# A change to a kernel

A Trainium2 kernel in raw Bass. Each change is traced through the code before it is run; then its result is given, and at the end why.

## The inputs

The reference program's inputs, by name, type and shape:

~~~text
L0_attn_x: float32 [8, 1024, 128]
L0_attn_ln_w: float32 [128]
L0_attn_ln_b: float32 [128]
L0_attn_in_proj_w: float32 [128, 800]
L0_attn_conv_w: float32 [512, 4]
L0_attn_conv_b: float32 [512]
L0_attn_dt_bias: float32 [32]
L0_attn_A_log: float32 [32]
L0_attn_D_skip: float32 [32]
L0_attn_rms_w: float32 [256]
L0_attn_out_proj_w: float32 [256, 128]
L0_attn_mlp_w1: float32 [128, 512]
L0_attn_mlp_b1: float32 [512]
L0_attn_mlp_w2: float32 [512, 128]
L0_attn_mlp_b2: float32 [128]
L0_ffn_Wr: float32 [128, 8]
L0_ffn_br: float32 [8]
L0_ffn_W1: float32 [8, 128, 512]
L0_ffn_b1: float32 [8, 512]
L0_ffn_W2: float32 [8, 512, 128]
L0_ffn_b2: float32 [8, 128]
~~~

## The kernel

This version passes the check below. Parts that the changes do not touch are left out, as marked.

~~~python
from contextlib import ExitStack
import concourse.bass as bass
from concourse import mybir
F32 = mybir.dt.float32
BF16 = mybir.dt.bfloat16
I32 = mybir.dt.int32
U32 = mybir.dt.uint32
ALU = mybir.AluOpType
ACT = mybir.ActivationFunctionType
AX = mybir.AxisListType
P = 128
SEQS, LEN, D = 8, 1024, 128
STEPS = LEN // P
TILES = SEQS * STEPS
TOKENS = SEQS * LEN
HEADS, HD, INNER, STATE = 32, 8, 256, 128
# ... lines 17 to 20 left out
CHUNK = 64
# ... lines 22 to 35 left out
def need(eng, sem, t, back=0):
    value = t + 1 - back
    if not isinstance(value, int) or value > 0:
        eng.wait_ge(sem, value)
carrier = [None]
def need_apart(eng, sem, t, back=0):
    need(eng, sem, t, back)
# ... lines 43 to 60 left out
def build(nc, x, ln_w, ln_b, in_proj_w, conv_w, conv_b, dt_bias, A_log, D_skip, rms_w, out_proj_w,
# ... lines 62 to 65 left out
    with ExitStack() as ctx:
# ... lines 67 to 71 left out
        def sem(name):
            s = nc.alloc_semaphore(name=name)
            stage_sems.append(s)
            return s
# ... lines 76 to 82 left out
        causal = sb("causal", [P, P])
# ... lines 84 to 126 left out
        minus_m, mr = sb("minus_m", [P, TILES]), sb("mean_rstd", [P, TILES])
        with ExitStack() as st:
# ... lines 129 to 134 left out
            QUARTERS = STEPS // 2
            QT = TILES // QUARTERS
            QC = QT * HEADS
            LOADS, FIRST, CONVS = 10, 5, 3
            WARM = 9
            xall = sbt("n_x", [P, TILES, D])
            hn = sbt("n_hn", [P, 2, SEQS, D])
            hc = sbt("n_hc", [P, SEQS - ONACT, D])
            stats = sbt("n_stats", [P, TILES, 6])
            sd2, scale2, sd1, shift2 = (sbt("n_" + n, [P, TILES]) for n in ("sd2", "scale2", "sd1", "shift2"))
            raws = sbt("n_raws", [P, 2, 512])
            eps2 = sbt("n_eps2", [P, 1])
            warm = sbt("n_warm", [P, 1])
            wo = sbt("n_wo", [P, 2, D])
            rmsw = sbt("n_rmsw", [P, 2])
            dtb = sbt("n_dtb", [P, HEADS])
            alog, expa, aneg = (sbt("n_" + n, [P, HEADS]) for n in ("alog", "expa", "aneg"))
            pT = [pst(f"n_pT{k}", [P, 2, 512]) for k in range(2)]
            pR, pX = pst("n_pR", [P, 512]), pst("n_pX", [P, 512])
            pE = [pst(f"n_pE{k}", [P, 512]) for k in range(2)]
            pC = [pE[0][:, :], pE[1][:, :], pT[0][:, 0, :], pT[0][:, 1, :]]
            pG = [[pT[1][:, 0, :], pT[1][:, 1, :], pR[:, :], pX[:, :]], pC]
            s_x = [sem(f"n_x{g}") for g in range(STEPS)]
            (loaded, s_first, s_zrow, s_mask, s_ident, s_ones, s_masks, s_eps, s_stat, s_agg, s_root, s_sc, s_sh, s_hna, s_hc, s_hnp,
             s_turn, s_aff, s_halo, s_raw, s_raws, s_back, s_rawr, s_min, s_exp, s_ln, s_a, s_neg, s_dt, s_da, s_pc, s_post, s_pre,
             s_pg, s_gap, s_fin, s_all, s_fold) = (
                 sem("n_" + n) for n in (
                     "loaded", "first", "zrow", "mask", "ident", "ones", "masks", "eps", "stat", "agg", "root", "sc", "sh", "hna", "hc",
                     "hnp", "turn", "aff", "halo", "raw", "raws", "back", "rawr", "min", "exp", "ln", "a", "neg", "dt", "da", "pc", "post",
                     "pre", "pg", "gap", "fin", "all", "fold"))
            s_convs, s_pu, s_whole, s_shifted = (sem("n_" + n) for n in ("convs", "pu", "whole", "shifted"))
            x_v = x.rearrange("b (s p) d -> s p b d", p=P)
# ... lines 167 to 173 stand in the diff
            def flat(f, q):
                return f[:, QT * q:QT * (q + 1), :].rearrange("p t h -> p (t h)")
            def flat_all(f):
                return f.rearrange("p t h -> p (t h)")
            @block.sync
            def _(sp):
                for g in range(STEPS):
                    sp.dma_start(xall[:, group(g), :], x_v[g]).then_inc(s_x[g], 16)
                for dst, src in ((w_in[:, :], in_proj_w[:, INNER:INNER + CONV]),
                                 (tap_w[:, :, :], conv_w.rearrange("(m p) k -> p m k", p=P)),
                                 (tap_b[:, :], conv_b.rearrange("(m p) -> p m", p=P))):
                    sp.dma_start(dst, src).then_inc(s_convs, 16)
                loads = [(wo[:, :, :], out_proj_w.rearrange("(c p) d -> p c d", p=P)),
                         (rmsw[:, :], rms_w.rearrange("(c p) -> p c", p=P)),
                         (dskip[:, :], D_skip.partition_broadcast(P)),
                         (w_z[:, :], in_proj_w[:, 0:INNER]),
                         (b1_col[:, :], mlp_b1.rearrange("(c p) -> p c", p=P)),
                         (brow[:, :], br.partition_broadcast(P)),
                         (b2row[:, :], mlp_b2.partition_broadcast(P)),
                         (w_m1[:, :], mlp_w1),
                         (w_m2[:, :, :], mlp_w2.rearrange("(c p) d -> p c d", p=P)),
                         (w_r[:, :], Wr)]
                assert len(loads) == LOADS
                for dst, src in loads:
                    sp.dma_start(dst, src).then_inc(loaded, 16)
                zeros = choice.rearrange("(n p r) d -> n p (r d)", p=P, r=8)
                sp.wait_ge(s_zrow, 1)
                for n in range(2 * TOKENS // (8 * P)):
                    sp.dma_start(zeros[n], zrow[:, :]).then_inc(filled, 16)
                sp.wait_ge(loaded, 16 * LOADS)
                need(sp, s_dt, QUARTERS - 1)
                sp.dma_start(decays[0], flat_all(dt)).then_inc(spilled, 16)
# ... lines 206 to 208 left out
            def _(g_):
# ... lines 210 to 216 left out
                g_.memset(causal[:, :], 1.0).then_inc(s_mask, 1)
# ... lines 218 to 237 left out
                def apply(g):
                    t = slice(SEQS * g + ONACT, SEQS * (g + 1))
                    wide = [P, SEQS - ONACT, D]
                    need(g_, s_agg, g)
                    need(g_, s_hnp, g, 1)
                    g_.tensor_tensor(hc[:, :, :], xall[:, t, :], mv[:, t, 0:1].broadcast_to(wide), ALU.subtract).then_inc(s_hc, 1)
                    need(g_, s_sc, g)
                    need(g_, s_hc, g)
                    need(g_, s_turn, g, 2)
                    g_.tensor_tensor(hn[:, g % 2, ONACT:SEQS, :], hc[:, :, :], scale2[:, t].unsqueeze(2).broadcast_to(wide),
                                     ALU.mult).then_inc(s_hnp, 1)
                def halo(g):
                    need(g_, s_aff, g)
                    g_.tensor_copy(xT[:, group(g + 1), 0:HALO], xT[:, group(g), P:XBLK]).then_inc(s_halo, 1)
                for g in range(STEPS):
                    apply(g)
                    if g >= 3:
                        halo(g - 3)
                for c in range(P // CHUNK):
                    part = causal[:, CHUNK * c:CHUNK * (c + 1)]
                    keep(part, CHUNK * c, 1, -1)
                    keep(part, -CHUNK * c, 0, 1)
                halo(STEPS - 3)
                halo(STEPS - 2)
            @block.tensor
            def _(pe):
                def idle(count):
                    for _ in range(count):
                        pe.matmul(pE[1][:, :], ones[:, :], zrow[:, 0:512], start=True, stop=True)
                def turn(g):
                    need(pe, s_hna, g)
                    need(pe, s_hnp, g)
                    need(pe, s_aff, g, 2)
                    for b in range(SEQS):
                        i = pe.transpose(pT[g % 2][:, b // 4, P * (b % 4):P * (b % 4 + 1)], hn[:, g % 2, b, :], ident[:, :])
                    i.then_inc(s_turn, 1)
# ... lines 274 to 279 stand in the diff
                    need(pe, s_raws, q, 1)
                    for c in range(4):
                        t = QT * q + 4 * c
                        i = pe.matmul(pR[HEADS * c:HEADS * (c + 1), :], w_dt[:, :], xT[:, t:t + 4, HALO:XBLK], start=True, stop=True)
                    i.then_inc(s_raw, 1)
                def back(q):
                    need(pe, s_raws, q)
                    need(pe, s_rawr, q, 1)
                    by_tile = pX[:, :].rearrange("p (c j h) -> p j c h", c=4, h=HEADS)
                    for j in range(4):
                        i = pe.transpose(by_tile[:, j], raws[:, q % 2, P * j:P * (j + 1)], ident[:, :])
                    i.then_inc(s_back, 1)
# ... lines 292 to 298 stand in the diff
                def gaps(h):
                    c0, c1, c2 = 2 * QC * h, 2 * QC * h + QC, 2 * QC * h + 2 * QC
                    da_all = flat_all(da)
                    def rows_of(r, a0, a1, bank, at, first):
                        r = slice(32 * r, 32 * (r + 1))
                        return pe.matmul(pG[h][bank][:, at:at + a1 - a0], ones[r, :], da_all[r, a0:a1], start=first, stop=not first,
                                         skip_group_check=True)
                    rows_of(0, c0, c1, 0, 0, True)
                    rows_of(1, c0, c1, 1, 0, True)
                    rows_of(2, c1, c2, 2, 0, True)
                    rows_of(3, c1 - QC // 2, c2 - QC // 2, 3, 0, True).then_inc(s_pg, 1)
                    pe.wait_ge(s_pg, 2 * h + 1)
                    rows_of(0, c1, c2, 3, 0, False)
                    rows_of(1, c1, c2, 2, 0, False)
                    rows_of(2, c0, c1, 1, 0, False)
                    if h:
                        i = rows_of(3, c0 - QC // 2, c1 - QC // 2, 0, 0, False)
                    else:
                        i = rows_of(3, 0, QC // 2, 0, QC // 2, False)
                    i.then_inc(s_pg, 1)
                pe.wait_ge(s_ones, 1)
                pe.wait_ge(s_zrow, 1)
                idle(WARM)
                pe.wait_ge(s_first, 16 * FIRST)
                pe.wait_ge(s_ident, 1)
                for g in range(STEPS):
                    if 3 <= g < 7:
                        project_first(g - 3)
                    turn(g)
                    if g >= 2 and g % 2 == 0:
                        raw(g // 2 - 1)
                    if g >= 3 and g % 2:
# ... lines 331 to 343 left out
            def _(a):
# ... lines 345 to 356 left out
                    a.activation(sd2[:, group(g)], mv[:, group(g), 1], ACT.Sqrt, bias=eps2[:, 0:1], scale=1.0 + EPS).then_inc(s_root, 1)
                def apply(g):
                    need(a, s_sh, g)
                    need(a, s_turn, g, 2)
                    for b in range(ONACT):
                        t = SEQS * g + b
                        i = a.activation(hn[:, g % 2, b, :], xall[:, t, :], ACT.Identity, bias=shift2[:, t:t + 1], scale=scale2[:, t:t + 1])
                    i.then_inc(s_hna, 1)
                def affine(g):
                    need(a, s_turn, g)
                    for h in range(2):
                        t = SEQS * g + 4 * h
                        i = a.activation(xT[:, t:t + 4, HALO:XBLK], pT[g % 2][:, h, :].rearrange("p (t c) -> p t c", c=P),
                                         ACT.Identity, bias=lnb[:, 0:1], scale=lnw[:, 0:1])
                    i.then_inc(s_aff, 1)
                def whole_tap(m):
                    need(a, s_pu, m)
                    a.activation(first_pair(cv[:, 0, m, :]), first_pair(first_u(m)), ACT.Identity,
                                 bias=tap_b[:, m:m + 1], scale=tap_w[:, m, TAPS - 1:TAPS]).then_inc(s_whole, 1)
                def kept(q):
                    need(a, s_raw, q)
                    need(a, s_back, q, 2)
                    a.activation(raws[:, q % 2, :], pR[:, :], ACT.Copy).then_inc(s_raws, 1)
                def exp(q):
                    need(a, s_min, q)
                    a.activation(flat(work, q), flat(work, q), ACT.Exp).then_inc(s_exp, 1)
                def ln(q):
                    need(a, s_exp, q)
                    a.activation(flat(work, q), flat(work, q), ACT.Ln, bias=1.0).then_inc(s_ln, 1)
                def powers(q):
                    need(a, s_pc, q)
                    a.activation(flat(pre, q), pC[q], ACT.Exp, scale=-1.0).then_inc(s_pre, 1)
# ... lines 389 to 398 stand in the diff
                        a.wait_ge(s_first, 16 * FIRST)
                    if g >= 2:
                        affine(g - 2)
                    if g >= 4 and g % 2 == 0:
# ... lines 403 to 408 stand in the diff
                exp(0)
                exp(1)
                affine(STEPS - 1)
                exp(2)
                kept(QUARTERS - 1)
                exp(3)
                for q in range(QUARTERS):
                    ln(q)
                for q in range(QUARTERS):
                    powers(q)
                for h in range(2):
                    a.wait_ge(s_pg, 2 * h + 2)
                    for dst, q, bank in ((gapA, 2 * h, 0), (gapB, 2 * h, 1), (gapB, 2 * h + 1, 2), (gapA, 2 * h + 1, 3)):
                        a.activation(flat(dst, q), pG[h][bank], ACT.Exp).then_inc(s_gap, 1)
            @block.vector
            def _(v):
                def statistics(g):
                    v.wait_ge(s_x[g], 16)
                    for b in range(SEQS):
                        i = v.bn_stats(stats[:, SEQS * g + b, :], xall[:, SEQS * g + b, :])
                    i.then_inc(s_stat, 1)
                def moments(g):
                    need(v, s_stat, g)
                    for b in range(SEQS):
                        i = v.bn_aggr(mv[:, SEQS * g + b, :], stats[:, SEQS * g + b, :])
                    i.then_inc(s_agg, 1)
                def invert(g):
                    need(v, s_root, g)
                    v.reciprocal(scale2[:, group(g)], sd2[:, group(g)]).then_inc(s_sc, 1)
                def shift(g):
                    need(v, s_sc, g)
                    need(v, s_agg, g)
                    v.scalar_tensor_tensor(out=shift2[:, group(g)], in0=mv[:, group(g), 0], scalar=-1.0, in1=scale2[:, group(g)],
                                           op0=ALU.mult, op1=ALU.mult).then_inc(s_sh, 1)
                def biased(q):
                    need(v, s_back, q)
                    v.tensor_tensor(dt[:, QT * q:QT * (q + 1), :], pX[:, :].rearrange("p (b h) -> p b h", h=HEADS),
                                    dtb[:, :].unsqueeze(1).broadcast_to([P, QT, HEADS]), ALU.add).then_inc(s_rawr, 1)
                def lesser(q):
                    need(v, s_rawr, q)
# ... lines 449 to 455 stand in the diff
                        for m in (m0, m0 + 1):
                            if by > 1:
                                v.wait_ge(s_shifted, k - 1)
                            to = first_pair(cv[:, 0, m, :])[:, :, by:P]
                            v.scalar_tensor_tensor(out=to, in0=first_pair(first_u(m))[:, :, 0:P - by], scalar=tap_w[:, m, tap:tap + 1], in1=to,
                                                   op0=ALU.mult, op1=ALU.add).then_inc(s_shifted, 1)
                            k += 1
                def decay(q):
                    need(v, s_ln, q)
                    v.scalar_tensor_tensor(out=flat(dt, q), in0=flat(dt, q), scalar=0.0, in1=flat(work, q),
                                           op0=ALU.max, op1=ALU.add).then_inc(s_dt, 1)
                    need(v, s_dt, q)
                    v.tensor_tensor(da[:, QT * q:QT * (q + 1), :], dt[:, QT * q:QT * (q + 1), :],
                                    aneg[:, :].unsqueeze(1).broadcast_to([P, QT, HEADS]), ALU.mult).then_inc(s_da, 1)
                def weighted(q):
                    need(v, s_pre, q)
                    v.tensor_tensor(flat(pre, q), flat(pre, q), flat(dt, q), ALU.mult).then_inc(s_fin, 1)
                for g in range(STEPS):
                    statistics(g)
                    if g >= 1:
                        invert(g - 1)
                    moments(g)
                    if g >= 1:
                        shift(g - 1)
                    if g == 6:
                        v.wait_ge(s_first, 16 * FIRST)
                        biased(0)
                    if g == 7:
                        lesser(0)
                invert(STEPS - 1)
                shift(STEPS - 1)
# ... lines 487 to 509 left out
        with ExitStack() as st:
            st.callback(stage_over)
            G2 = 2
            PAIRS = TILES // G2
            W = G2 * P
            WI = G2 * INNER
            BACK = SEQS // G2
            def sbt(name, shape, dt=F32):
                return st.enter_context(nc.sbuf_tensor(name, shape, dt))
            def pst(name, shape=[P, 512]):
                return st.enter_context(nc.psum_tensor(name, shape, F32))
            bs = sbt("s_bs", [P, 2, W])
            cs = sbt("s_cs", [P, 3, W])
            xt = sbt("s_xt", [P, 2, WI])
            bt = sbt("s_bt", [P, 2, W])
            xa = sbt("s_xa", [P, 3, WI])
            dx = sbt("s_dx", [P, 4, WI])
            gm = sbt("s_gm", [P, 3, W])
            sa = sbt("s_sa", [P, 3, WI])
            sB = sbt("s_sb", [P, 2, WI])
            y1 = sbt("s_y1", [P, 2, WI])
            y2 = sbt("s_y2", [P, WI])
            zs = sbt("s_zs", [P, 2, WI])
            yg = sbt("s_yg", [P, 2, WI])
            sq = sbt("s_sq", [P, G2, INNER])
            yt = sbt("s_yt", [P, 2, WI])
            extremes = sbt("s_extremes", [P, 8])
            extreme = sbt("s_extreme", [P, 2])
            farther = sbt("s_farther", [P, 1])
            inverse = sbt("s_inverse", [P, 1])
            farthest = sbt("s_farthest", [P, 1])
            pU = [pst("s_pU0"), pst("s_pU1")]
            pS = [pst("s_pSa"), pst("s_pSb")]
            pTr, pG, pY, pO = (pst("s_" + n) for n in ("pTr", "pG", "pY", "pO"))
            (s_ptx, s_ptb, s_xt, s_bt, s_bs, s_cs, s_pg, s_gm, s_xa, s_dx, s_ps, s_sa, s_ua, s_sb, s_st, s_py, s_y1,
             s_y2, s_pz, s_zs, s_yg, s_sq, s_pyt, s_yt, s_po, s_o) = (sem("s_" + n) for n in (
                 "ptx", "ptb", "xt", "bt", "bs", "cs", "pg", "gm", "xa", "dx", "ps", "sa", "ua", "sb", "st", "py", "y1",
                 "y2", "pz", "zs", "yg", "sq", "pyt", "yt", "po", "o"))
# ... lines 548 to 554 stand in the diff
                    for lag, stage in stages:
                        if 0 <= i - lag < PAIRS:
                            stage(i - lag)
            def heads(ap):
                return ap.rearrange("p (h c) -> p h c", c=HD)
            def spread(f, p):
                return f[:, G2 * p:G2 * (p + 1), :].rearrange("p t h -> p (t h)").unsqueeze(2).broadcast_to([P, G2 * HEADS, HD])
            def columns(m):
                return pU[m % 2][:, 0:G2 * XBLK].rearrange("p (t c) -> p t c", c=XBLK)
            def by_tile(ap):
                return ap.rearrange("p (t c) -> p t c", t=G2)
            def mine(p):
                q = G2 * (p % BACK)
                return state[:, q:q + G2, :].rearrange("p t c -> p (t c)")
            @block.sync
            def _(sp):
                sp.dma_start(x_first[:, :, :], x.rearrange("b (s p) d -> s p b d", p=P)[0]).then_inc(s_xf, 16)
            @block.gpsimd
            def _(g):
                def carry_a(p):
                    need(g, s_py, p, 3)
                    need(g, s_ua, p, 3)
                    need(g, s_st, p, BACK)
                    g.tensor_tensor(heads(sa[:, p % 3, :]), heads(mine(p)), spread(gapA, p), ALU.mult).then_inc(s_sa, 1)
                def scale(p):
                    need(g, s_xt, p)
                    need(g, s_py, p, 3)
                    g.tensor_tensor(heads(xa[:, p % 3, :]), heads(xt[:, p % 2, :]), spread(pre, p), ALU.mult).then_inc(s_xa, 1)
                def skip(p):
                    need(g, s_y2, p, 4)
                    g.tensor_tensor(dx[:, p % 4, :].rearrange("p (t h c) -> p t h c", t=G2, c=HD),
                                    xt[:, p % 2, :].rearrange("p (t h c) -> p t h c", t=G2, c=HD),
                                    dskip[:, :].unsqueeze(1).unsqueeze(3).broadcast_to([P, G2, HEADS, HD]), ALU.mult).then_inc(s_dx, 1)
                def gated(p):
                    need(g, s_y1, p)
                    need(g, s_dx, p)
                    need(g, s_yg, p, 1)
                    g.tensor_tensor(y2[:, :], y1[:, p % 2, :], dx[:, p % 4, :], ALU.add).then_inc(s_y2, 1)
                    need(g, s_y2, p)
                    need(g, s_zs, p)
# ... lines 595 to 600 stand in the diff
                staged([(1, carry_a), (1, scale), (3, gated), (1, skip)])
            @block.tensor
            def _(pe):
                def project(m):
                    def stage(p):
                        if p == 0:
                            return
                        if m < 2:
                            need(pe, s_tap[3][m + 2], p, 2)
                        else:
                            need(pe, s_tap[3][m - 2], p, 1)
                        pe.matmul(pU[m % 2][:, 0:G2 * XBLK], w_in[:, P * m:P * (m + 1)],
                                  xT[:, G2 * p:G2 * (p + 1), :].rearrange("p t c -> p (t c)"), start=True, stop=True).then_inc(s_u[m], 1)
                    return stage
                def turn_x(p):
                    need(pe, s_bt, p, 1)
                    need(pe, s_tap[3][0], p, 1)
                    need(pe, s_tap[3][1], p, 1)
                    for t in range(G2):
                        for m in range(2):
                            i = pe.transpose(pTr[:, INNER * t + P * m:INNER * t + P * (m + 1)], cv[:, p % 2, m, P * t:P * (t + 1)], ident[:, :])
                    i.then_inc(s_ptx, 1)
                def turn_b(p):
                    need(pe, s_xt, p)
                    need(pe, s_tap[3][2], p, 1)
                    for t in range(G2):
                        i = pe.transpose(pTr[:, P * t:P * (t + 1)], cv[:, p % 2, 2, P * t:P * (t + 1)], ident[:, :])
                    i.then_inc(s_ptb, 1)
                def gram(p):
                    need(pe, s_bs, p)
# ... lines 631 to 638 stand in the diff
                    for t in range(G2):
                        i = pe.matmul(pG[:, INNER * t:INNER * (t + 1)], xT[:, G2 * p + t, HALO:XBLK], w_z[:, :], start=True, stop=True)
                    i.then_inc(s_pz, 1)
                def states(p):
                    need(pe, s_bt, p)
                    need(pe, s_xa, p)
                    need(pe, s_st, p, 1)
                    for t in range(G2):
                        for c in range(2):
                            r = slice(CHUNK * c, CHUNK * (c + 1))
                            i = pe.matmul(pS[c][:, INNER * t:INNER * (t + 1)], bt[r, p % 2, P * t:P * (t + 1)],
                                          xa[r, p % 3, INNER * t:INNER * (t + 1)], start=True, stop=True)
                    i.then_inc(s_ps, 1)
                def outputs(p):
                    need(pe, s_gm, p)
                    need(pe, s_y1, p, 1)
                    for t in range(G2):
                        n = slice(INNER * t, INNER * (t + 1))
                        pe.matmul(pY[:, n], gm[:, p % 3, P * t:P * (t + 1)], xa[:, p % 3, n], start=(t == 0), stop=False,
                                  skip_group_check=True)
                    need(pe, s_sa, p)
                    need(pe, s_sb, p)
                    for t in range(G2):
                        n = slice(INNER * t, INNER * (t + 1))
                        for c, carried in enumerate((sa[:, p % 3, n], sB[:, p % 2, n])):
                            r = slice(CHUNK * c, CHUNK * (c + 1))
                            i = pe.matmul(pY[r, n], cs[:, p % 3, P * t + CHUNK * c:P * t + CHUNK * (c + 1)], carried, start=False, stop=True,
                                          skip_group_check=True)
                    i.then_inc(s_py, 1)
                def turn_out(p):
                    need(pe, s_yg, p)
                    need(pe, s_o, p, 1)
                    for c in range(2 * G2):
                        i = pe.transpose(pO[:, P * c:P * (c + 1)], yg[:, p % 2, P * c:P * (c + 1)], ident[:, :])
                    i.then_inc(s_pyt, 1)
                def out_project(p):
                    need(pe, s_yt, p)
                    for t in range(G2):
# ... lines 677 to 686 left out
            def _(a):
                def first_tap(m):
                    def stage(p):
# ... lines 690 to 699 left out
                        a.activation(by_tile(cv[:, p % 2, m, :]), columns(m)[:, :, 0:P], ACT.Identity,
                                     bias=tap_b[:, m:m + 1], scale=tap_w[:, m, 0:1]).then_inc(s_tap[0][m], 1)
                    return stage
                def silu_b(p):
                    need(a, s_tap[3][2], p, 1)
                    need(a, s_pg, p, 2)
                    a.activation(bs[:, p % 2, :], cv[:, p % 2, 2, :], ACT.Silu).then_inc(s_bs, 1)
                def silu_c(p):
                    need(a, s_tap[3][3], p, 1)
                    need(a, s_py, p, 3)
                    a.activation(cs[:, p % 3, :], cv[:, p % 2, 3, :], ACT.Silu).then_inc(s_cs, 1)
# ... lines 711 to 715 left out
                def silu_bt(p):
                    need(a, s_ptb, p)
                    need(a, s_ps, p, 2)
                    a.activation(bt[:, p % 2, :], pTr[:, 0:W], ACT.Silu).then_inc(s_bt, 1)
                def silu_z(p):
                    need(a, s_pz, p)
                    need(a, s_yg, p, 2)
                    a.activation(zs[:, p % 2, :], pG[:, 0:WI], ACT.Silu).then_inc(s_zs, 1)
# ... lines 724 to 727 left out
                def squares(p):
                    for t in range(G2):
                        need(a, s_sq, G2 * p + t, G2)
                        a.activation(sq[:, t, :], yg[:, p % 2, INNER * t:INNER * (t + 1)], ACT.Square,
                                     accum_out=ssq[:, G2 * p + t:G2 * p + t + 1]).then_inc(s_sq, 1)
                def projected(p):
                    need(a, s_po, p)
                    if p == 0:
                        a.wait_ge(spilled, 32)
                    a.activation(proj[:, G2 * p:G2 * (p + 1), :].rearrange("p t d -> p (t d)"), pO[:, 0:W], ACT.Copy).then_inc(s_o, 1)
                def residual_first(p):
                    q = p - PAIRS + FRONT
                    if q < 0:
                        return
                    if q == 0:
                        a.wait_ge(s_xf, 16)
                        a.wait_ge(s_mm, 1)
                    for i in range(2):
                        t = 2 * q + i
                        a.activation(res[:, q, i, :], x_first[:, t, :], ACT.Identity, bias=minus_m[:, t:t + 1], scale=rstd[:, t:t + 1])
                staged([(0, first_tap(0)), (0, first_tap(1)), (1, silu_b), (1, silu_c), (5, projected), (1, silu_x), (0, first_tap(2)),
                        (0, first_tap(3)), (1, silu_bt), (4, turned), (4, squares), (2, silu_z), (2, residual_first)])
            @block.vector
            def _(v):
                def taps(m0):
                    def stage(p):
                        if p == 0:
                            return
                        for tap in range(1, TAPS):
                            for m in (m0, m0 + 1):
                                need(v, s_tap[tap - 1][m], p, 1)
                                v.scalar_tensor_tensor(out=by_tile(cv[:, p % 2, m, :]), in0=columns(m)[:, :, tap:tap + P],
                                                       scalar=tap_w[:, m, tap:tap + 1], in1=by_tile(cv[:, p % 2, m, :]),
                                                       op0=ALU.mult, op1=ALU.add).then_inc(s_tap[tap][m], 1)
                    return stage
# ... lines 763 to 770 stand in the diff
                    v.tensor_tensor(pS[0][:, 0:WI], sa[:, p % 3, :], pS[0][:, 0:WI], ALU.add).then_inc(s_ua, 1)
                def carry_b(p):
                    need(v, s_ua, p)
                    need(v, s_py, p, 2)
                    v.tensor_tensor(heads(sB[:, p % 2, :]), heads(pS[0][:, 0:WI]), spread(gapB, p), ALU.mult).then_inc(s_sb, 1)
                def add_b(p):
                    need(v, s_sb, p)
                    v.tensor_tensor(mine(p), sB[:, p % 2, :], pS[1][:, 0:WI], ALU.add).then_inc(s_st, 1)
                def scaled(p):
                    need(v, s_py, p)
                    need(v, s_y2, p, 2)
                    v.tensor_tensor(heads(y1[:, p % 2, :]), heads(pY[:, 0:WI]), spread(post, p), ALU.mult).then_inc(s_y1, 1)
                def extremes_of(p):
                    if 4 <= p < 12:
                        k = p - 4
                        part = post[:, TILES // 4 * (k // 2):TILES // 4 * (k // 2 + 1), :].rearrange("p t h -> p (t h)")
                        v.tensor_reduce(extremes[:, 4 * (k % 2) + k // 2:4 * (k % 2) + k // 2 + 1], part, AX.X,
                                        ALU.min if k % 2 else ALU.max).then_inc(s_far, 1)
                    if p == 14:
                        v.wait_ge(s_far, 8)
                        v.tensor_reduce(extreme[:, 0:1], extremes[:, 0:4], AX.X, ALU.max).then_inc(s_ext, 1)
                        v.tensor_reduce(extreme[:, 1:2], extremes[:, 4:8], AX.X, ALU.min).then_inc(s_ext, 1)
                    if p == 15:
                        v.wait_ge(s_ext, 2)
                        v.reciprocal(inverse[:, :], extreme[:, 1:2]).then_inc(s_inv, 1)
                    if p == 16:
                        v.wait_ge(s_inv, 1)
                        v.tensor_tensor(farther[:, :], inverse[:, :], extreme[:, 0:1], ALU.max).then_inc(s_all, 1)
                staged([(0, extremes_of), (0, taps(0)), (1, mask), (3, scaled), (0, taps(2)), (2, add_a), (2, carry_b), (2, add_b)])
                v.wait_ge(s_row, 1)
                v.tensor_reduce(farthest[0:1, :], pTr[0:1, 0:P], AX.X, ALU.max).then_inc(s_all, 1)
                v.wait_ge(s_all, 2)
# ... lines 803 to 805 left out
        with nc.If(is_steep > 0):
            with ExitStack() as st:
# ... lines 808 to 816 left out
                xs, bs, cs, bt, ud, ed, wt = (sbt("g_" + n, [P, P]) for n in ("xs", "bs", "cs", "bt", "ud", "ed", "wt"))
# ... lines 818 to 824 left out
                pTr, pG, pD, pY, pS, pO = (pst("g_" + n) for n in ("pTr", "pG", "pD", "pY", "pS", "pO"))
                (s_masks, s_const, s_done, s_u, s_tap, s_xs, s_b, s_c, s_z, s_pz, s_ptr, s_xt, s_bt, s_da, s_sums, s_exp, s_pg,
                 s_g, s_xd, s_xr, s_dx, s_ud, s_pd, s_ed, s_w, s_py, s_pi, s_ps, s_dec, s_ya, s_yb, s_yc, s_yg, s_pyt, s_yt,
                 s_po) = (sem("g_" + n) for n in (
# ... lines 829 to 831 left out
                s_dts = sem("g_dts")
# ... lines 833 to 837 left out
                def over_channels(f):
                    return f.unsqueeze(2).broadcast_to([P, HEADS, HD])
# ... lines 840 to 856 left out
                def _(pe):
                    pe.wait_ge(s_masks, 4)
                    with pe.Fori(0, TILES) as t:
# ... lines 860 to 866 left out
                        pe.matmul(pG[:, P:P + INNER], xs[:, :], w_z[:, :], start=True, stop=True).then_inc(s_pz, 1)
# ... lines 868 to 880 left out
                        pe.matmul(pG[:, 0:P], bs[:, :], cs[:, :], start=True, stop=True).then_inc(s_pg, 1)
# ... lines 882 to 889 left out
                        pe.matmul(pS[:, 0:INNER], cs[:, :], at_tile(state, t & (SEQS - 1)), start=True, stop=True).then_inc(s_pi, 1)
# ... lines 891 to 902 left out
                def _(a):
                    with a.Fori(0, TILES) as t:
# ... lines 905 to 910 left out
                        a.activation(zs[:, :], pG[:, P:P + INNER], ACT.Silu).then_inc(s_z, 1)
# ... lines 912 to 914 left out
                        a.activation(bs[:, :], cv[:, 2, :], ACT.Silu).then_inc(s_b, 1)
                        a.activation(cs[:, :], cv[:, 3, :], ACT.Silu).then_inc(s_c, 1)
# ... lines 917 to 930 left out
                def _(v):
# ... lines 932 to 936 left out
                    with v.Fori(0, TILES) as t:
# ... lines 938 to 954 left out
                        v.tensor_tensor(gram_[:, :], pG[:, 0:P], upto[:, :], ALU.mult).then_inc(s_g, 1)
# ... lines 956 to 974 left out
        with ExitStack() as st:
# ... lines 976 to 999 left out
            s_x = [sem(f"m_x{k}") for k in range(2)]
            (s_r, s_res, s_h0, s_h0b, s_pT, s_hT, s_ph, s_h1a, s_h1b, s_pm, s_at, s_un, s_x1, s_xl, s_keep, s_px, s_xlT, s_pl,
             s_lg, s_hn) = (sem("m_" + n) for n in (
                 "r", "res", "h0", "h0b", "pT", "hT", "ph", "h1a", "h1b", "pm", "at", "un", "xone", "xl", "keep", "px",
                 "xlT", "pl", "lg", "hn"))
            s_ph2 = sem("m_ph2")
            s_extra2 = sem("m_extra2")
            s_st = [sem(f"m_st{i}") for i in range(3)]
            s_var = [sem(f"m_var{i}") for i in range(3)]
            s_sd = [sem(f"m_sd{i}") for i in range(3)]
            s_rs = [sem(f"m_rs{i}") for i in range(3)]
# ... lines 1011 to 1026 left out
            def _(g_):
                def residual_bias(g, m):
                    need_apart(g_, s_h0, g)
                    need_apart(g_, s_at, g, 8)
                    g_.tensor_tensor(h0b[:, m], h0[:, m % NB], b2row[:, :].unsqueeze(1).broadcast_to([P, G, D]), ALU.add).then_inc(s_h0b, 1)
# ... lines 1032 to 1075 left out
            def _(v):
# ... lines 1077 to 1132 left out
                def logit(g, m):
                    need(v, s_pl, g)
                    v.tensor_tensor(tiles(logits, g), pL[:, 0:G * EXPERTS].rearrange("p (a e) -> p a e", e=EXPERTS),
                                    brow[:, :].unsqueeze(1).broadcast_to([P, G, EXPERTS]), ALU.add).then_inc(s_lg, 1)
# ... lines 1137 to 1187 left out
        with ExitStack() as st:
# ... lines 1189 to 1209 left out
            s_hot, s_mm, s_rows = sem("r_hot"), sem("r_mm"), sem("r_rows")
            s_here, s_high, s_low, s_bits = (sem("r_" + n) for n in ("here", "high", "low", "bits"))
# ... lines 1212 to 1225 left out
            pG, pC, pI = pst("r_pG"), pst("r_pC"), pst("r_pI")
            s_c, s_v, s_ex, s_exp, s_q, s_pg, s_tot, s_end, s_off, s_pos, s_pi, s_go = (
                sem("r_" + n) for n in ("c", "v", "ex", "exp", "q", "pg", "tot", "end", "off", "pos", "pi", "go"))
            s_digit, s_cand, s_later, s_found, s_cnt_v, s_cnt_a, s_hi, s_low_i, s_lo, s_fine = (
                sem("r_" + n) for n in ("digit", "cand", "later", "found", "cnt_v", "cnt_a", "hi", "low_i", "lo", "fine"))
# ... lines 1231 to 1247 left out
            def twice(ap, i, width):
                return ap[:, bass.ds(SET * i, SET), :].unsqueeze(2).broadcast_to([P, SET, width // 2, 2])
            def counted(ap, width):
                return ap[:, :].rearrange("p (c two) -> p c two", two=2).unsqueeze(1).broadcast_to([P, SET, width // 2, 2])
            def paired(ap):
                return ap.rearrange("p s (c two) -> p s c two", two=2)
            def over_e(ap):
                return ap.unsqueeze(2).broadcast_to([P, TILES, E])
# ... lines 1256 to 1258 left out
            def _(g):
# ... lines 1260 to 1272 left out
                for b_, s_, m_ in ((0, -16, 1), (15, 16, -1)):
                    g.affine_select(out=se, in_=se, compare_op=ALU.is_ge, fill=0.0, base=b_, pattern=[[s_, E], [0, 16]],
# ... lines 1275 to 1299 left out
            def _(a):
# ... lines 1301 to 1313 left out
                def low_digit(j, k):
                    i = 4 * j + k
                    need(a, s_mm, i, 4)
# ... lines 1317 to 1320 left out
            def _(pe):
                for q in range(4):
                    pe.wait_ge(s_q, q + 1)
                    pe.transpose(pG[:, P * q:P * (q + 1)], gq[:, q, :], ident[:, :]).then_inc(s_pg, 1)
# ... lines 1325 to 1336 left out
                def place(j, k):
# ... lines 1338 to 1345 left out
                    ins.then_inc(s_mm, 1)
                sets(pe, place)
            @block.vector
            def _(v):
# ... lines 1350 to 1354 left out
                def first_of(first, weight):
                    link(v.tensor_tensor(w[:, :, :], eq[:, :, :], rev[:, :].unsqueeze(1).broadcast_to([P, TILES, E]), ALU.mult))
# ... lines 1357 to 1382 left out
                link(v.tensor_copy(gT[:, :], pG[:, :]))
# ... lines 1384 to 1459 left out
                for c, f in enumerate((f1, f2)):
# ... lines 1461 to 1464 left out
                    link(v.tensor_copy(lane_of[:, TILES * c:TILES * (c + 1), :], part_i[:, :].unsqueeze(2).broadcast_to([P, TILES, 2])))
                    link(v.tensor_scalar(part_i[:, :], slot[:, :], 7, None, ALU.logical_shift_right))
                    link(v.tensor_copy(col_of[:, TILES * c:TILES * (c + 1), :], part_i[:, :].unsqueeze(2).broadcast_to([P, TILES, 2])))
                def mark(j, k):
# ... lines 1469 to 1471 left out
                    need(v, s_mm, i, 4)
# ... lines 1473 to 1476 left out
                v.wait_ge(s_mm, SETS)
# ... lines 1478 to 1492 left out
        with ExitStack() as st:
# ... lines 1494 to 1532 left out
            s_in = [sem(f"c_in{g}") for g in range(GROUPS)]
            (s_ys2, s_st, s_var, s_nm, s_sd, s_rs, s_sh, s_yna, s_ot, s_out) = (
                sem("c_" + n) for n in ("ys", "st", "var", "minus", "sd", "rs", "shift", "yna", "ot", "out"))
# ... lines 1536 to 1538 left out
            def of_group(g):
                return slice(first_tile[g], first_tile[g + 1])
# ... lines 1541 to 1551 left out
            s_we = [sem("e_we0"), sem("e_we1")]
            s_xg = [sem(f"e_xg{k}") for k in range(RING)]
            s_scat = [sem(f"e_scat{k}") for k in range(RING)]
            (s_rows, s_turned, s_bias, s_g1, s_g2, s_gate, s_pt, s_xgT, s_ph, s_h, s_po, s_o, s_pb, s_yo) = (
                sem("e_" + n) for n in ("rows", "turned", "bias", "g1", "g2", "gate", "pt", "xgT", "ph", "h", "po", "o", "pb", "yo"))
# ... lines 1557 to 1561 left out
            def columns(n):
                return slice(starts[n], starts[n + 1])
# ... lines 1564 to 1684 left out
            def _(v):
# ... lines 1686 to 1698 left out
                def results(n):
# ... lines 1700 to 1704 left out
                    v.tensor_tensor(yo[:, k, 0:w, :], pB[:, 0:P * w].rearrange("p (i d) -> p i d", d=D),
                                    gate[:, k, 0:w].unsqueeze(2).broadcast_to([P, w, D]), ALU.mult).then_inc(s_yo, 1)
# ... lines 1707 to 1744 left out
~~~

## The check

Each version is built for the chip and then run in the instruction-level simulator with its race detector on. The run must end, and the outputs must be finite and agree with the reference within bounds. A version can fail by a data race, a semaphore race, a deadlock, NaN or inf, wrong values, a read of memory that it has not written, or a refusal by the build. The simulator fills memory that was never written with NaN and refuses most reads of bytes that still belong to an earlier tile.

## Change 1, to the kernel above

~~~diff
--- before.py
+++ after.py
@@ -167,7 +167,7 @@
             def first_pair(f):
                 return f.rearrange("p (t c) -> p t c", t=2)
             def first_u(m):
-                return pE[m // 2][:, 2 * P * (m % 2):2 * P * (m % 2 + 1)]
+                return pE[m % 2][:, 2 * P * (m // 2):2 * P * (m // 2 + 1)]
             block = st.enter_context(nc.Block())
             def group(g):
                 return slice(SEQS * g, SEQS * (g + 1))
@@ -274,6 +274,7 @@
                 def project_first(m):
                     pe.wait_ge(s_convs, 16 * CONVS)
                     need(pe, s_aff, 0)
+                    need(pe, s_whole, m, 2)
                     pe.matmul(first_u(m), w_in[:, P * m:P * (m + 1)], xT[:, 0:2, HALO:XBLK], start=True, stop=True).then_inc(s_pu, 1)
                 def raw(q):
                     need(pe, s_aff, 2 * q + 1)
@@ -292,7 +293,7 @@
                 def sums(q):
                     need(pe, s_da, q)
                     if q < 2:
-                        pe.wait_ge(s_shifted, 6 * (q + 1))
+                        pe.wait_ge(s_shifted, 12)
                     if q >= 2:
                         need(pe, s_aff, STEPS - 1)
                     pe.matmul(pC[q], centre[:, :], flat(da, q), start=True, stop=True).then_inc(s_pc, 1)
@@ -389,10 +390,10 @@
                     a.activation(flat(post, q), pC[q], ACT.Exp).then_inc(s_post, 1)
                 for g in range(STEPS):
                     root(g)
-                    if g == 4:
+                    if g == 5:
                         a.wait_ge(s_convs, 16 * CONVS)
-                    if g >= 4:
-                        whole_tap(g - 4)
+                    if g >= 5:
+                        whole_tap(g - 5)
                     if g >= 1:
                         apply(g - 1)
                     if g == 2:
@@ -403,6 +404,7 @@
                         kept(g // 2 - 2)
                 apply(STEPS - 1)
                 affine(STEPS - 2)
+                whole_tap(3)
                 kept(QUARTERS - 2)
                 a.activation(sd1[:, :], mv[:, :, 1], ACT.Sqrt, bias=eps[:, 0:1]).then_inc(s_root, 1)
                 a.activation(expa[:, :], alog[:, :], ACT.Exp).then_inc(s_a, 1)
@@ -449,7 +451,7 @@
                     v.scalar_tensor_tensor(out=flat(work, q), in0=flat(dt, q), scalar=-1.0, in1=flat(dt, q),
                                            op0=ALU.mult, op1=ALU.min).then_inc(s_min, 1)
                 def shifted_taps(m0):
-                    need(v, s_whole, m0 + 1)
+                    need(v, s_whole, 3)
                     k = 3 * m0
                     for tap in range(TAPS - 2, -1, -1):
                         by = TAPS - 1 - tap
@@ -548,7 +550,7 @@
             s_u, s_tap0, s_tap1, s_tap2, s_tap3 = ([sem(f"s_{n}{m}") for m in range(4)] for n in ("u", "ta", "tb", "tc", "td"))
             s_tap = [s_tap0, s_tap1, s_tap2, s_tap3]
             s_far, s_ext, s_inv, s_all, s_row = (sem("s_" + n) for n in ("far", "ext", "inv", "all", "row"))
-            s_xf, s_mr, s_mm = (sem("s_" + n) for n in ("xfirst", "mr", "mm"))
+            s_xf, s_mr, s_mm, s_gz = (sem("s_" + n) for n in ("xfirst", "mr", "mm", "gzero"))
             block = st.enter_context(nc.Block())
             def staged(stages):
                 for i in range(PAIRS + max(lag for lag, _ in stages)):
@@ -595,6 +597,7 @@
                     need(g, s_sq, G2 * p + 1, 2 * G2)
                     need(g, s_pyt, p, 2)
                     g.tensor_tensor(yg[:, p % 2, :], y2[:, :], zs[:, p % 2, :], ALU.mult).then_inc(s_yg, 1)
+                g.memset(gm[:, :, :], 0.0).then_inc(s_gz, 1)
                 g.tensor_tensor(mr[:, :], mean[:, :], rstd[:, :], ALU.mult).then_inc(s_mr, 1)
                 g.wait_ge(s_mr, 1)
                 g.tensor_scalar(minus_m[:, :], mr[:, :], -1.0, None, ALU.mult).then_inc(s_mm, 1)
@@ -631,8 +634,9 @@
                     need(pe, s_cs, p)
                     need(pe, s_zs, p, 2)
                     for t in range(G2):
-                        r = slice(P * t, P * (t + 1))
-                        i = pe.matmul(pG[:, r], bs[:, p % 2, r], cs[:, p % 3, r], start=True, stop=True)
+                        for c in range(P // CHUNK):
+                            r = slice(P * t + CHUNK * c, P * t + CHUNK * (c + 1))
+                            i = pe.matmul(pG[CHUNK * c:CHUNK * (c + 1), r], bs[:, p % 2, r], cs[:, p % 3, r], start=True, stop=True)
                     i.then_inc(s_pg, 1)
                 def project_z(p):
                     need(pe, s_gm, p + 1 if p + 1 < PAIRS else p)
@@ -763,8 +767,13 @@
                 def mask(p):
                     need(v, s_pg, p)
                     need(v, s_py, p, 3)
-                    v.tensor_tensor(by_tile(gm[:, p % 3, :]), by_tile(pG[:, 0:W]), causal[:, :].unsqueeze(1).broadcast_to([P, G2, P]),
-                                    ALU.mult).then_inc(s_gm, 1)
+                    if p == 0:
+                        v.wait_ge(s_gz, 1)
+                    for c in range(P // CHUNK):
+                        r = slice(CHUNK * c, CHUNK * (c + 1))
+                        i = v.tensor_tensor(by_tile(gm[r, p % 3, :])[:, :, r], by_tile(pG[r, 0:W])[:, :, r],
+                                            causal[r, r].unsqueeze(1).broadcast_to([CHUNK, G2, CHUNK]), ALU.mult)
+                    i.then_inc(s_gm, 1)
                 def add_a(p):
                     need(v, s_ps, p)
                     need(v, s_sa, p)
~~~

### Trace

1. Hunks in order.
- H1 `first_u(m)`: bank `pE[m % 2]`, columns `256*(m // 2)` onward.
- H2 `project_first`: new wait on `s_whole`, back 2.
- H3 `sums`: `s_shifted` wait becomes 12 for q = 0, 1.
- H4 ScalarE loop: `s_convs` wait at g = 5; `whole_tap(g - 5)` for g = 5..7.
- H5 `whole_tap(3)` after `affine(STEPS - 2)`.
- H6 `shifted_taps`: waits `s_whole >= 4`.
- H7 new semaphore `s_gz`.
- H8 GpSimd `memset` of `gm`, increments `s_gz`.
- H9 `gram`: 64×64 diagonal blocks of `pG`.
- H10 `mask`: diagonal blocks of `gm`, `pG`, `causal`; waits `s_gz` at p = 0.

2. H1, layout. m = 0 goes to `pE[0][:, 0:256]`, m = 1 to `pE[1][:, 0:256]`, m = 2 to `pE[0][:, 256:512]`, m = 3 to `pE[1][:, 256:512]`. Writer and both readers go through `first_u`. `idle` writes `pE[1]` earlier on the same engine.

3. H2, bank guards. Can a matmul write a bank while ScalarE reads it? `need(pe, s_whole, m, 2)` has value m − 1: none for m = 0, 1; 1 for m = 2; 2 for m = 3. So `project_first(2)` into `pE[0]` follows `whole_tap(0)`, and `project_first(3)` into `pE[1]` follows `whole_tap(1)`. `whole_tap(m)` waits `s_pu >= m + 1`. While `whole_tap(2)` reads `pE[0]`, TensorE can be writing only `pE[1]`. Each `start=True` clears bits only, so the first half's data stays. Both banks are guarded.

4. H2, H4, H5, cycle? TensorE order: g=5: `project_first(2)`, `turn(5)`, `back(1)`; g=6: `project_first(3)`, `turn(6)`, `raw(2)`; g=7: `turn(7)`, `back(2)`. ScalarE order: g=5: `root(5)`, `whole_tap(0)`, `apply(4)`, `affine(3)`; g=6: `root(6)`, `whole_tap(1)`, `apply(5)`, `affine(4)`, `kept(1)`; g=7: `root(7)`, `whole_tap(2)`, `apply(6)`, `affine(5)`; then `apply(7)`, `affine(6)`, `whole_tap(3)`.
- `whole_tap(0)` needs `project_first(0)` at TensorE g=3, which needs only `affine(0)` (ScalarE g=2) and sits behind `turn(2)`, needing `apply(2)` at ScalarE g=3. Satisfied. `project_first(2)` then proceeds.
- `whole_tap(1)` needs `project_first(1)` at g=4, behind `turn(3)` and `back(0)`; these need `apply(3)` and `kept(0)`, both at ScalarE g=4. `project_first(3)` then proceeds once `turn(5)` has `apply(5)`, which follows `whole_tap(1)` and needs `turn(3)`.
- `whole_tap(2)` needs `project_first(2)`, behind `turn(4)` and `raw(1)`, needing `apply(4)` and `affine(3)` at ScalarE g=5.
- `whole_tap(3)` needs `project_first(3)`, behind `turn(5)` and `back(1)`, needing `kept(1)` at ScalarE g=6.
- `root(g)` depends on VectorE's loop; its `biased(0)` at g=6 needs `back(0)`, issued at TensorE g=3, ahead of the new waits.
Every new wait points at an instruction that does not depend on the waiter.

5. H6. `need(v, s_whole, 3)` is value 4, reached after the four `whole_tap` calls; the count 3 + 1 matches. Both `shifted_taps` calls now read `pE[0]` and `pE[1]` after all `whole_tap` reads and, through `s_pu`, after all projections. The call sites, lines 487 to 509, are left out. Before `whole_tap(3)` the latest that ScalarE needs from VectorE is `shift(7)` for `apply(7)`, printed before line 487, and `affine(6)` needs `turn(6)`, which needs `shift`/`invert` of g=6. TensorE's `back(2)` at g=7 needs `biased(1)`, whose position is unseen, but nothing before `whole_tap(3)` depends on it: `turn(6)` precedes it. No cycle arises wherever the calls stand after `shift(STEPS - 1)`.

6. H3. Each `shifted_taps` call makes 3 taps × 2 = 6 increments, consistent with the old `6 * (q + 1)`; two calls give 12. `sums(0)` writes `pC[0] = pE[0]`, now read by m = 0 and 2, so by both calls; `sums(1)` likewise for `pE[1]`. Value 12 is the final count and covers both. A cycle would need the second call to stand behind something dependent on `sums(0)`, such as `weighted(0)`; that order is left out. `gaps(1)` reuses `pC` after `sums` on the same engine.

7. H7, H8. One more semaphore against the 256 on the core, of which some are reserved. `gm` is SBUF, legal for GpSimd, shape [128, 3, 256]. Its neighbour, the `mr` product, touches other tensors. `s_gz` gets one increment and one wait for 1. `mask(0)` waits before the first VectorE write; `mask(1)` and `mask(2)` issue behind that wait. `outputs(p)` reads `gm` after `s_gm`, hence after the memset. GpSimd issues it first, with nothing to block it.

8. H9, legality. For t = 0, c = 1: r = 64:128, output `pG[64:128, 64:128]`, stationary `bs[:, slot, 64:128]` is [128, 64], moving [128, 64]. For t = 1, c = 0: r = 128:192, partitions 0:64. The Trainium skill, "TensorE: Matmul & The Clock Gate", states that the output's start partition sets the column tile, at 0/32/64/96; 0 and 64 are legal. All four matmuls use the same row tile, and the Trainium skill, "PSUM — Partial Sum Buffer", allows different column tiles in one bank. Each is a single `start=True, stop=True` group that overwrites. Matmuls complete in order, so the increment on the last one covers all four.

9. H10, reads and values. `by_tile(pG[r, 0:W])[:, :, r]` for c = 0 reads partitions 0:64, columns 0:64 and 128:192; for c = 1 partitions 64:128, columns 64:128 and 192:256. These are exactly the four blocks of step 8, so the stale `project_z` data elsewhere in the bank is not read. One input is PSUM, one SBUF, all starting at partition 0 or 64. The off-diagonal blocks of `gm` stay zero from the memset. Did the old mask zero them too? The loop over `c` applies two `keep` calls per 64-column part, with bases `CHUNK * c` and `-CHUNK * c` and opposite partition signs: an upper causal bound and a lower bound at the chunk start. The body of `keep` is left out; the arguments and the per-chunk `carried` terms in `outputs` fit a block-diagonal mask, giving equal values.

10. H10, ordering. Two VectorE instructions, increment on the second only. They write disjoint partitions and neither reads the other's output. The PSUM page gives the VectorE queue as strict FIFO; it does not state completion order for this pair. The same form, one increment on the last of several instructions, carries `statistics`. `s_gm` still counts one per p, so `project_z` and `outputs` waits keep their meaning, and `need(v, s_py, p, 3)` precedes both writes to slot p % 3.

11. Weighing. No fault was found that is certain. The riskiest new access is `project_first(2)` writing `pE[0]` while `whole_tap(0)` reads it, closed by `need(pe, s_whole, m, 2)`; next is `sums` over `pE`, closed by the wait for 12. Residual doubt lies with the unseen VectorE order and the single `s_gm` increment. The forecast is a pass.

Verdict before the run: it passes the check (chance of passing: 80 in 100).

### Result

The version passed the check.

## Why change 1 passed

A near version failed with a data race:

~~~text
PsumBankConflict: PSUM bank conflict (core 0): Activation READ(n_pE0) and the earlier PE WRITE(n_pE0) both use PSUM bank 6, partitions 0-31, and nothing orders them: the earlier instruction is PE instruction #51 and engine Activation is only synchronized with PE instructions through #38.
Prior Instruction I-278 :  PE Matmult wait:S[n_aff]>=1 out=[dt.float32@n_pE0_set+256:[[512, 128], [1, 256]]] in=[dt.float32@arena_set+3:[[9432, 128], [131, 2], [1, 128]], dt.float32@w_in_set+128:[[512, 128], [1, 128]]] start_tensor_calc=True stop_tensor_calc=True tile_size=(128, 128) tile_position=(0, 0)  update:S[n_pu]++1
[cut]
~~~

From that version to this one:

~~~diff
--- before.py
+++ after.py
@@ -168,5 +168,5 @@
                 return f.rearrange("p (t c) -> p t c", t=2)
             def first_u(m):
-                return pE[m // 2][:, 2 * P * (m % 2):2 * P * (m % 2 + 1)]
+                return pE[m % 2][:, 2 * P * (m // 2):2 * P * (m // 2 + 1)]
             block = st.enter_context(nc.Block())
             def group(g):
@@ -275,4 +275,5 @@
                     pe.wait_ge(s_convs, 16 * CONVS)
                     need(pe, s_aff, 0)
+                    need(pe, s_whole, m, 2)
                     pe.matmul(first_u(m), w_in[:, P * m:P * (m + 1)], xT[:, 0:2, HALO:XBLK], start=True, stop=True).then_inc(s_pu, 1)
                 def raw(q):
@@ -293,5 +294,5 @@
                     need(pe, s_da, q)
                     if q < 2:
-                        pe.wait_ge(s_shifted, 6 * (q + 1))
+                        pe.wait_ge(s_shifted, 12)
                     if q >= 2:
                         need(pe, s_aff, STEPS - 1)
@@ -451,5 +452,5 @@
                                            op0=ALU.mult, op1=ALU.min).then_inc(s_min, 1)
                 def shifted_taps(m0):
-                    need(v, s_whole, m0 + 1)
+                    need(v, s_whole, 3)
                     k = 3 * m0
                     for tap in range(TAPS - 2, -1, -1):
~~~

The rule comes from the Trainium skill, "PSUM — Partial Sum Buffer", and the message agrees with it: two engines on one bank × quadrant collide even on disjoint columns.

I-278 writes `n_pE0_set+256` from `w_in_set+128`, which is `project_first(1)` under the old `pE[m // 2]`. The ScalarE reader is likely `whole_tap(0)`, which waits only for `s_pu >= 1`. The count fits: 9 `idle` matmuls, 24 transposes and 4 `raw(0)` matmuls put `project_first(0)` at #38. The 13 steps to #51 fit `turn(3)` with 8, likely `back(0)` with 4, and the matmul.

In the original kernel `whole_tap(0)` stood before `apply(3)`. `turn(3)` waits for `apply(3)` through `s_hna`, and `project_first(1)` follows `turn(3)`, so the write came after the read. With `whole_tap(g - 5)` the read falls after `apply(3)`, and that chain is lost.

The line that keeps this version right is `pE[m % 2]`, which sends `project_first(1)` to `pE[1]`. The bank is now shared by m and m + 2. `need(pe, s_whole, m, 2)` orders that pair, with values 1 and 2 for m = 2 and 3. The shifted chain (`whole_tap(0)`, `apply(4)`, `turn(4)`, `project_first(2)`) likely orders it too; a version without the wait was not run. The pass settles nothing about the chip.

The trace in hindsight. Steps 2 and 3 decided it: the bank map and the `s_whole` values 1 and 2. The trace missed that the delay of `whole_tap` is what made the old layout unsafe.

Step 3, "TensorE can be writing only `pE[1]`", is false: `turn(5)` can be writing `pT[1]` then.

Step 4, "needs only `affine(0)`", is false: `project_first(0)` also waits `s_convs >= 48`.

Step 5, "No cycle arises wherever the calls stand after `shift(STEPS - 1)`", is too broad: a call behind `weighted(0)` would close a cycle through the wait for 12 in `sums(0)`, as step 6 says.

Left-out lines carried steps 4 (places of `back`), 5 and 6 (VectorE call order, place of `gaps`) and 9 (body of `keep`, a guess). Step 10 leaned on the form of `statistics`. The result settles, for the simulator, the cycle doubt, the mask values and the single `s_gm` increment.

To carry over. When a PSUM reader is moved later in its engine's loop, list every matmul that writes the same bank, other columns included, and check whether the indirect chain of waits that used to order them still passes through the reader.
